# A change to a kernel

A Trainium2 kernel in Tile for eight cores. Each change is traced through the code before it is run; then its result is given, and at the end why.

## The inputs

From the reference program:

~~~python
kernel_name = 'mk_adaln_d1_jaxref_r8_66064e'
~~~

The reference program's inputs, by name, type and shape, before any split over the cores:

~~~text
L0_attn_x: bfloat16 [8, 512, 128]
L0_attn_Wq: bfloat16 [128, 128]
L0_attn_bq: bfloat16 [128]
L0_attn_Wk: bfloat16 [128, 128]
L0_attn_bk: bfloat16 [128]
L0_attn_Wv: bfloat16 [128, 128]
L0_attn_bv: bfloat16 [128]
L0_attn_Wo: bfloat16 [128, 128]
L0_attn_bo: bfloat16 [128]
L0_ffn_gamma: bfloat16 [128]
L0_ffn_beta: bfloat16 [128]
L0_ffn_Wg: bfloat16 [8, 128]
L0_ffn_bg: bfloat16 [8]
L0_ffn_W1: bfloat16 [8, 512, 128]
L0_ffn_b1: bfloat16 [8, 512]
L0_ffn_W2: bfloat16 [8, 128, 512]
L0_ffn_b2: bfloat16 [8, 128]
L0_c: bfloat16 [8, 128]
L0_wmod: bfloat16 [128, 768]
~~~

## The kernel

This version passes the check below.

~~~python
import contextlib
from concourse import mybir
F32 = mybir.dt.float32
BF = mybir.dt.bfloat16
ALU = mybir.AluOpType
ACT = mybir.ActivationFunctionType
AX = mybir.AxisListType
ET = mybir.EngineType
def input_shard_spec():
    ax = ("core_a", "core_b", "hbm")
    return {"L0_attn_x": (ax, None, None), "L0_c": (ax, None)}
def kernel(tc, ins, outs):
    nc = tc.nc
    with contextlib.ExitStack() as ctx:
        ctx.enter_context(tc.manual_schedule(engines={ET.Activation, ET.PE, ET.DVE, ET.Pool, ET.SP}))
        _body(tc, nc, ins, outs[0], ctx)
def _body(tc, nc, ins, out, ctx):
    V, S, G, T, SP = nc.vector, nc.scalar, nc.gpsimd, nc.tensor, nc.sync
    P, J, D, H, E, DF = 128, 4, 128, 16, 8, 512
    s = float((8 ** 0.5) ** (-0.25))
    cp = ctx.enter_context(tc.tile_pool(name="const", bufs=1))
    wp = ctx.enter_context(tc.tile_pool(name="work", bufs=1))
    gp = ctx.enter_context(tc.tile_pool(name="gel", bufs=7))
    ph = ctx.enter_context(tc.psum_pool(name="ph", bufs=3))
    pt = ctx.enter_context(tc.psum_pool(name="pt", bufs=2))
    py = ctx.enter_context(tc.psum_pool(name="py", bufs=3))
    def c(shape, dt, name):
        return cp.tile(shape, dt, name=name)
    def w_(shape, dt, name):
        return wp.tile(shape, dt, name=name)
    S.preload_act_table_set("natural_log_exp_and_others")
    x = c([P, J, D], BF, "x")
    SP.dma_start(out=x[:], in_=ins["L0_attn_x"][0].rearrange("(p j) d -> p j d", p=P))
    ccol = c([P, 1], BF, "ccol")
    gam = c([P, 2], BF, "gam")
    wmod = c([P, 6, D], BF, "wmod")
    wqv = c([P, 2, D], BF, "wqv")
    b1 = c([1, E * DF], BF, "b1")
    with nc.allow_non_contiguous_dma(reason="128 element columns"):
        S.dma_start(out=ccol[:], in_=ins["L0_c"].rearrange("o d -> d o"))
        S.dma_start(out=wmod[:], in_=ins["L0_wmod"].rearrange("d (k f) -> d k f", k=6))
        SP.dma_start(out=wqv[:, 0, :], in_=ins["L0_attn_Wq"][:, :])
        SP.dma_start(out=wqv[:, 1, :], in_=ins["L0_attn_Wv"][:, :])
        SP.dma_start(out=gam[:, 0:1], in_=ins["L0_ffn_gamma"].rearrange("(d o) -> d o", o=1))
        SP.dma_start(out=gam[:, 1:2], in_=ins["L0_ffn_beta"].rearrange("(d o) -> d o", o=1))
        SP.dma_start(out=b1[:], in_=ins["L0_ffn_b1"].rearrange("(o e) f -> o (e f)", o=1))
    w1t = c([P, 1, E * DF], BF, "w1t")
    SP.dma_start_transpose(out=w1t[:], in_=ins["L0_ffn_W1"].rearrange("e f d -> (e f) d"))
    wo = c([P, D], BF, "wo")
    SP.dma_start(out=wo[:], in_=ins["L0_attn_Wo"][:, :])
    bo = c([1, D], BF, "bo")
    SP.dma_start(out=bo[:], in_=ins["L0_attn_bo"][None, :])
    wg = c([E, D], BF, "wg")
    SP.dma_start(out=wg[:], in_=ins["L0_ffn_Wg"][:, :])
    bg = c([1, E], BF, "bg")
    SP.dma_start(out=bg[:], in_=ins["L0_ffn_bg"][None, :])
    b2 = c([E, D], BF, "b2")
    SP.dma_start(out=b2[:], in_=ins["L0_ffn_b2"][:, :])
    w2t = c([P, 4, E * D], BF, "w2t")
    SP.dma_start_transpose(out=w2t[:], in_=ins["L0_ffn_W2"].rearrange("e d f -> (e d) f"))
    bqv = c([P, 2, D], BF, "bqv")
    G.memset(bqv[:], 0.0)
    G.dma_start(out=bqv[0:1, 0, :], in_=ins["L0_attn_bq"][None, :])
    G.dma_start(out=bqv[0:1, 1, :], in_=ins["L0_attn_bv"][None, :])
    ident = c([P, P], BF, "ident")
    G.memset(ident[:], 0.0)
    G.affine_select(out=ident[:], in_=ident[:], compare_op=ALU.not_equal, fill=1.0, base=0,
                    pattern=[[-1, P]], channel_multiplier=1)
    drop = c([P, P], BF, "drop")
    G.affine_select(out=drop[:], in_=ident[:], compare_op=ALU.not_equal, fill=-1.0, base=-127,
                    pattern=[[0, P]], channel_multiplier=1)
    mask = c([P, H, 8], BF, "mask")
    G.memset(mask[:], s * s)
    G.affine_select(out=mask[:], in_=mask[:], compare_op=ALU.is_ge, fill=0.0, base=0,
                    pattern=[[-8, H], [0, 8]], channel_multiplier=1)
    G.affine_select(out=mask[:], in_=mask[:], compare_op=ALU.is_ge, fill=0.0, base=7,
                    pattern=[[8, H], [0, 8]], channel_multiplier=-1)
    half = c([P, 64], F32, "half")
    G.memset(half[:], -0.5)
    ones = c([P, P], BF, "ones")
    V.memset(ones[:], 1.0)
    negs = c([P, P], BF, "negs")
    V.memset(negs[:], -1.0)
    epst = c([P, 1], F32, "epst")
    V.memset(epst[:], 1e-5)
    elast = c([1, P], BF, "elast")
    V.memset(elast[:], 0.0)
    V.memset(elast[:, P - 1:P], 1.0)
    xn3 = w_([P, J, D], BF, "xn3")
    V.memset(xn3[:, :, D - 1:D], 1.0)
    def warm(n):
        dps = py.tile([P, 4, P], F32, name="dps", tag="y")
        for _ in range(n):
            T.matmul(dps[:], lhsT=ones[:], rhs=ones[:].unsqueeze(1).to_broadcast([P, 4, P]), start=True, stop=True)
    def rstd_act(var_ap, n, name):
        ln = w_([P, n], F32, name + "ln")
        S.activation(out=ln[:], in_=var_ap, func=ACT.Ln, bias=epst[:])
        r = w_([P, n], F32, name + "rs")
        S.activation(out=r[:], in_=ln[:], func=ACT.Exp, scale=-0.5)
        return r
    def rstd_of(var_ap, n, name):
        r = w_([P, n], F32, name + "rs")
        G.tensor_scalar_add(r[:], var_ap, 1e-5)
        G.tensor_tensor(out=r[:], in0=r[:], in1=half[:, 0:n], op=ALU.pow)
        return r
    st1 = w_([P, J, 6], F32, "st1")
    mv1 = w_([P, J, 2], F32, "mv1")
    xn1 = w_([P, J, D], BF, "xn1")
    h1t = w_([P, J, P], BF, "h1t")
    en = w_([P, 1], F32, "en")
    S.activation(out=en[:], in_=ccol[:], func=ACT.Exp, scale=-1.0)
    V.bn_stats(out=st1[:, 0, :], in_=x[:, 0, :])
    V.bn_stats(out=st1[:, 1, :], in_=x[:, 1, :])
    V.tensor_scalar_add(en[:], en[:], 1.0)
    V.bn_aggr(out=mv1[:, 0, :], in_=st1[:, 0, :])
    V.bn_aggr(out=mv1[:, 1, :], in_=st1[:, 1, :])
    V.reciprocal(en[:], en[:])
    V.bn_stats(out=st1[:, 2, :], in_=x[:, 2, :])
    sil = w_([P, 1], F32, "sil")
    V.tensor_tensor(out=sil[:], in0=en[:], in1=ccol[:], op=ALU.mult)
    V.bn_stats(out=st1[:, 3, :], in_=x[:, 3, :])
    shl = w_([P, 2], BF, "shl")
    V.tensor_copy(out=shl[:, 0:1], in_=sil[:])
    V.bn_aggr(out=mv1[:, 2, :], in_=st1[:, 2, :])
    V.bn_aggr(out=mv1[:, 3, :], in_=st1[:, 3, :])
    V.tensor_tensor(out=shl[:, 1:2], in0=sil[:], in1=shl[:, 0:1], op=ALU.subtract)
    r1 = [rstd_act(mv1[:, 2 * h:2 * h + 2, 1], 2, "l1%d" % h) for h in range(2)]
    warm(8)
    mcol_ps = pt.tile([P, 2], F32, name="mcol_ps", tag="t")
    for k in range(2):
        for i in range(2):
            T.matmul(mcol_ps[:, k:k + 1], lhsT=wmod[:, k, :], rhs=shl[:, i:i + 1], start=(i == 0), stop=(i == 1))
    def ln1(hf):
        h1_ps = pt.tile([P, 2, P], BF, name="h1_ps", tag="t")
        for i, j in enumerate((2 * hf, 2 * hf + 1)):
            V.tensor_scalar(out=xn1[:, j, :], in0=x[:, j, :], scalar1=mv1[:, j, 0:1], scalar2=r1[hf][:, i:i + 1],
                            op0=ALU.subtract, op1=ALU.mult)
            T.transpose(h1_ps[:, i, :], xn1[:, j, :], ident[:])
        return h1_ps
    h1a = ln1(0)
    mcol = w_([P, 2], F32, "mcol")
    V.tensor_copy(out=mcol[:, 0:1], in_=mcol_ps[:, 0:1])
    V.tensor_scalar_add(mcol[:, 1:2], mcol_ps[:, 1:2], 1.0)
    h1b = ln1(1)
    V.tensor_scalar(out=h1t[:, 0:2, :], in0=h1a[:], scalar1=mcol[:, 1:2], scalar2=mcol[:, 0:1],
                    op0=ALU.mult, op1=ALU.add)
    S.activation(out=h1t[:, 2:4, :], in_=h1b[:], func=ACT.Identity, scale=mcol[:, 1:2], bias=mcol[:, 0:1])
    q_ps = []
    for hf in range(2):
        qp = ph.tile([P, 2, 2, D], F32, name="qp", tag="h")
        q_ps.append(qp)
        T.matmul(qp[:], lhsT=ones[:], rhs=bqv[:].unsqueeze(1).to_broadcast([P, 2, 2, D]), start=True, stop=False)
    for hf in range(2):
        for i in range(2):
            T.matmul(q_ps[hf][:, i], lhsT=h1t[:, 2 * hf + i, :], rhs=wqv[:], start=False, stop=(i == 1))
    sbc = w_([P, 2, P], BF, "sbc")
    for i in range(2):
        V.tensor_copy(out=sbc[:, i, :], in_=shl[:, i:i + 1].to_broadcast([P, P]))
    gamf = c([P, 2], F32, "gamf")
    V.tensor_copy(out=gamf[:], in_=gam[:])
    R = c([P, P], BF, "R")
    V.tensor_scalar_mul(R[:], drop[:], gamf[:, 0:1])
    V.tensor_copy(out=R[:, P - 1:P], in_=gam[:, 1:2])
    w1f = c([P, E, DF], BF, "w1f")
    def fold_w1(ex):
        fp = ph.tile([P, DF], F32, name="fp", tag="h")
        T.matmul(fp[:], lhsT=R[:], rhs=w1t[:, 0, ex * DF:(ex + 1) * DF], start=True, stop=False)
        T.matmul(fp[:], lhsT=elast[:], rhs=b1[:, ex * DF:(ex + 1) * DF], start=False, stop=True)
        S.copy(out=w1f[:, ex, :], in_=fp[:])
    mrow_ps = py.tile([P, 4, D], F32, name="mrow_ps", tag="y")
    for i in range(2):
        T.matmul(mrow_ps[:], lhsT=sbc[:, i, :], rhs=wmod[:, 2:6, :], start=(i == 0), stop=(i == 1))
    warm(1)
    v = w_([P, J, D], BF, "v")
    qs = w_([P, J, H, 8], BF, "qs")
    qt = w_([P, J, P], BF, "qt")
    mneg = w_([P, 2], F32, "mneg")
    mr = c([P, 4, D], F32, "mr")
    qmax = w_([P, J, H], F32, "qmax")
    qd = w_([P, J, H, 8], F32, "qd")
    e = w_([P, J, H, 8], BF, "e")
    es = w_([P, J, H], F32, "es")
    hs = [slice(0, 2), slice(2, 4)]
    B4 = [P, 2, H, 8]
    for hf in range(2):
        q5 = q_ps[hf][:, :, 0, :].rearrange("p j (h c) -> p j h c", c=8)
        V.tensor_reduce(out=qmax[:, hs[hf]], in_=q5, axis=AX.X, op=ALU.max)
    for hf in range(2):
        q5 = q_ps[hf][:, :, 0, :].rearrange("p j (h c) -> p j h c", c=8)
        V.tensor_tensor(out=qd[:, hs[hf]], in0=q5, in1=qmax[:, hs[hf]].unsqueeze(3).to_broadcast(B4), op=ALU.subtract)
        if hf == 0:
            S.copy(out=mr[:, 0, :], in_=mrow_ps[:, 0, :])
        S.activation(out=e[:, hs[hf]], in_=qd[:, hs[hf]], func=ACT.Exp)
    for hf in range(2):
        S.copy(out=v[:, hs[hf], :], in_=q_ps[hf][:, :, 1, :])
    S.copy(out=mr[:, 1:4, :], in_=mrow_ps[:, 1:4, :])
    qsf = qs[:].rearrange("p j h c -> p j (h c)")
    V.tensor_reduce(out=es[:, hs[0]], in_=e[:, hs[0]], axis=AX.X, op=ALU.add)
    V.reciprocal(es[:, hs[0]], es[:, hs[0]])
    V.tensor_reduce(out=es[:, hs[1]], in_=e[:, hs[1]], axis=AX.X, op=ALU.add)
    V.tensor_tensor(out=qs[:, hs[0]], in0=e[:, hs[0]], in1=es[:, hs[0]].unsqueeze(3).to_broadcast(B4), op=ALU.mult)
    V.reciprocal(es[:, hs[1]], es[:, hs[1]])
    V.tensor_tensor(out=qs[:, hs[1]], in0=e[:, hs[1]], in1=es[:, hs[1]].unsqueeze(3).to_broadcast(B4), op=ALU.mult)
    fold_w1(0)
    warm(1)
    fold_w1(1)
    warm(1)
    kin_ps = py.tile([P, J, D], F32, name="kin_ps", tag="y")
    qtps = []
    for hf in range(2):
        qtp = pt.tile([P, 2, P], BF, name="qtp", tag="t")
        for i in range(2):
            T.transpose(qtp[:, i, :], qsf[:, 2 * hf + i, :], ident[:])
        V.tensor_reduce(out=mneg[:, hf:hf + 1], in_=qtp[:], axis=AX.XY, op=ALU.max)
        qtps.append(qtp)
        if hf == 0:
            fold_w1(2)
    T.matmul(kin_ps[:], lhsT=ident[:], rhs=qsf, start=True, stop=False)
    fold_w1(3)
    gt = c([P, 4, D], F32, "gt")
    gates = c([P, 2, D], F32, "gates")
    wog = c([P, D], BF, "wog")
    bog = c([P, D], BF, "bog")
    G.memset(bog[:], 0.0)
    def gate(i, k):
        g = mr[:, k, :]
        G.tensor_scalar(out=gt[:, 2 + i, :], in0=g, scalar1=0.0, scalar2=2.0, op0=ALU.is_ge, op1=ALU.mult)
        G.tensor_scalar_add(gt[:, 2 + i, :], gt[:, 2 + i, :], -1.0)
        G.tensor_tensor(out=gt[:, i, :], in0=gt[:, 2 + i, :], in1=g, op=ALU.mult)
        G.tensor_scalar_max(gt[:, i, :], gt[:, i, :], 0.25)
        G.tensor_tensor(out=gates[:, i, :], in0=gt[:, 2 + i, :], in1=gt[:, i, :], op=ALU.mult)
    gate(0, 0)
    G.tensor_tensor(out=wog[:], in0=wo[:], in1=gates[:, 0, :], op=ALU.mult)
    G.tensor_tensor(out=bog[0:1, :], in0=bo[:], in1=gates[0:1, 0, :], op=ALU.mult)
    G.tensor_scalar_add(mr[:, 2, :], mr[:, 2, :], 1.0)
    gate(1, 3)
    mbc = w_([P, P], BF, "mbc")
    V.scalar_tensor_tensor(out=mbc[:], in0=mneg[:, 0:1].to_broadcast([P, P]), scalar=mneg[:, 1:2], in1=negs[:],
                           op0=ALU.max, op1=ALU.mult)
    T.matmul(kin_ps[:], lhsT=mbc[:], rhs=ident[:].unsqueeze(1).to_broadcast([P, J, D]), start=False, stop=True)
    ek = w_([P, J, D], BF, "ek")
    S.activation(out=ek[:], in_=kin_ps[:], func=ACT.Exp, scale=s)
    for hf in range(2):
        S.copy(out=qt[:, hs[hf], :], in_=qtps[hf][:])
    warm(1)
    x1_ps = []
    for hf in range(2):
        xp = py.tile([P, 2, D], F32, name="xp", tag="y")
        x1_ps.append(xp)
        T.matmul(xp[:], lhsT=ident[:], rhs=x[:, hs[hf], :], start=True, stop=False)
        T.matmul(xp[:], lhsT=ones[:], rhs=bog[:].unsqueeze(1).to_broadcast([P, 2, D]), start=False, stop=False)
        if hf == 0:
            ct_ps = ph.tile([P, P], F32, name="ct_ps", tag="h")
            sum_ps = pt.tile([P, 1], F32, name="sum_ps", tag="t")
            for j in range(J):
                T.matmul(ct_ps[:], lhsT=v[:, j, :], rhs=ek[:, j, :], start=(j == 0), stop=(j == J - 1))
            for j in range(J):
                T.matmul(sum_ps[:], lhsT=ek[:, j, :], rhs=ones[:, 0:1], start=(j == 0), stop=(j == J - 1))
    fold_w1(4)
    ct = w_([P, P], BF, "ct")
    V.tensor_tensor(out=ct[:], in0=ct_ps[:], in1=mask[:].rearrange("p h c -> p (h c)"), op=ALU.mult)
    rk = w_([P, 1], F32, "rk")
    V.reciprocal(rk[:], sum_ps[:])
    m_ps = ph.tile([P, D], F32, name="m_ps", tag="h")
    T.matmul(m_ps[:], lhsT=ct[:], rhs=wog[:], start=True, stop=True)
    fold_w1(5)
    mm = w_([P, D], BF, "mm")
    V.tensor_scalar_mul(mm[:], m_ps[:], rk[:])
    for j in range(J):
        T.matmul(x1_ps[j // 2][:, j % 2, :], lhsT=qt[:, j, :], rhs=mm[:], start=False, stop=(j % 2 == 1))
    wgt_ps = pt.tile([P, E], BF, name="wgt_ps", tag="t")
    T.transpose(wgt_ps[:], wg[:], ident[0:E, 0:E])
    wgt = c([P, E], BF, "wgt")
    S.copy(out=wgt[:], in_=wgt_ps[:])
    wgf_ps = pt.tile([P, E], F32, name="wgf_ps", tag="t")
    T.matmul(wgf_ps[:], lhsT=R[:], rhs=wgt[:], start=True, stop=False)
    T.matmul(wgf_ps[:], lhsT=elast[:], rhs=bg[:], start=False, stop=True)
    wghl = c([P, 2, E], BF, "wghl")
    S.copy(out=wghl[:, 0, :], in_=wgf_ps[:])
    st2 = w_([P, J, 6], F32, "st2")
    mv2 = w_([P, J, 2], F32, "mv2")
    st3 = w_([P, J, 6], F32, "st3")
    mv3 = w_([P, J, 2], F32, "mv3")
    t1 = w_([P, J, D], F32, "t1")
    h2 = w_([P, J, D], F32, "h2")
    x1s = w_([P, J, D], F32, "x1s")
    xft = w_([P, J, P], BF, "xft")
    def X1(j):
        return x1_ps[j // 2][:, j % 2, :]
    def bn(j, st, mv, src):
        V.bn_stats(out=st[:, j, :], in_=src)
    def T1(j):
        V.scalar_tensor_tensor(out=t1[:, j, :], in0=X1(j), scalar=mv2[:, j, 0:1], in1=mr[:, 2, :],
                               op0=ALU.subtract, op1=ALU.mult)
    def H2(j):
        V.scalar_tensor_tensor(out=h2[:, j, :], in0=t1[:, j, :], scalar=r2[j], in1=mr[:, 1, :],
                               op0=ALU.mult, op1=ALU.add)
    def XN3(j):
        V.tensor_scalar(out=xn3[:, j, 0:D - 1], in0=h2[:, j, 0:D - 1], scalar1=mv3[:, j, 0:1],
                        scalar2=r3[j], op0=ALU.subtract, op1=ALU.mult)
    def AG(j, mv, st):
        V.bn_aggr(out=mv[:, j, :], in_=st[:, j, :])
    r2 = [None] * J
    r3 = [None] * J
    def R2(j, f):
        r = f(mv2[:, j:j + 2, 1], 2, "r2%d" % j)
        r2[j], r2[j + 1] = r[:, 0:1], r[:, 1:2]
    def R3(j, n, f):
        r = f(mv3[:, j:j + n, 1], n, "r3%d" % j)
        for k in range(n):
            r3[j + k] = r[:, k:k + 1]
    def B2(j):
        bn(j, st2, mv2, X1(j))
    def B3(j):
        bn(j, st3, mv3, h2[:, j, :])
    def XFT(j, eng=None):
        xf_ps = pt.tile([P, P], BF, name="xf_ps", tag="t")
        T.transpose(xf_ps[:], xn3[:, j, :], ident[:])
        if eng is V:
            V.tensor_copy(out=xft[:, j, :], in_=xf_ps[:])
        else:
            S.copy(out=xft[:, j, :], in_=xf_ps[:])
    B2(0)
    B2(1)
    AG(0, mv2, st2)
    AG(1, mv2, st2)
    R2(0, rstd_act)
    T1(0)
    B2(2)
    B2(3)
    S.copy(out=x1s[:, 0:2, :], in_=x1_ps[0][:])
    H2(0)
    AG(2, mv2, st2)
    B3(0)
    AG(3, mv2, st2)
    R2(2, rstd_of)
    AG(0, mv3, st3)
    R3(0, 1, rstd_act)
    S.preload_act_table(ACT.Gelu)
    fold_w1(6)
    fold_w1(7)
    S.copy(out=x1s[:, 2:4, :], in_=x1_ps[1][:])
    warm(2)
    T1(1)
    H2(1)
    XN3(0)
    B3(1)
    XFT(0, V)
    AG(1, mv3, st3)
    R3(1, 1, rstd_of)
    V.tensor_tensor(out=wghl[:, 1, :], in0=wgf_ps[:], in1=wghl[:, 0, :], op=ALU.subtract)
    w2g = c([P, 4, 2, D], BF, "w2g")
    w2v = w2t[:].rearrange("p f (e d) -> p f e d", e=E)
    late = [lambda: T1(2), lambda: H2(2), lambda: XN3(1), lambda: T1(3), lambda: H2(3)]
    later = [lambda: B3(2), lambda: B3(3), lambda: (AG(2, mv3, st3), AG(3, mv3, st3), R3(2, 2, rstd_of)),
             lambda: XN3(2), lambda: XN3(3)]
    def weave(steps, other):
        for k, st in enumerate(steps):
            st()
            if other and k % 2 == 0:
                other.pop(0)()
    w = w_([P, J, E], F32, "w")
    mine = w_([P, J, D], BF, "mine")
    def logits(j, n):
        lg = pt.tile([P, n, E], F32, name="lg_ps", tag="t")
        for i in range(n):
            for k in range(2):
                T.matmul(lg[:, i, :], lhsT=xft[:, j + i, :], rhs=wghl[:, k, :], start=(k == 0), stop=(k == 1))
        return lg
    def gating(hf, n, lg):
        h = slice(hf, hf + n)
        n3 = [P, n, E]
        t8, ld, sel, th, dn, pe = [w_(n3, F32, "%s%d" % (k, hf)) for k in ("t8", "ld", "sel", "th", "dn", "pe")]
        zs = w_([P, n, 2], F32, "zs%d" % hf)
        den = w_([P, n], F32, "den%d" % hf)
        return [
            lambda: [V.max(out=t8[:, i, :], in_=lg[:, i, :]) for i in range(n)],
            lambda: (V.tensor_tensor(out=ld[:], in0=lg[:], in1=t8[:, :, 0:1].to_broadcast(n3), op=ALU.subtract),
                     S.activation(out=th[:], in_=ld[:], func=ACT.Tanh, scale=0.5)),
            lambda: V.tensor_tensor(out=sel[:], in0=lg[:], in1=t8[:, :, 1:2].to_broadcast(n3), op=ALU.is_ge),
            lambda: V.tensor_scalar(out=dn[:], in0=th[:], scalar1=-1.0, scalar2=1.0, op0=ALU.mult, op1=ALU.add),
            lambda: V.reciprocal(dn[:], dn[:]),
            lambda: V.scalar_tensor_tensor(out=pe[:], in0=th[:], scalar=1.0, in1=dn[:], op0=ALU.add, op1=ALU.mult),
            lambda: V.tensor_reduce(out=zs[:, :, 0], in_=pe[:], axis=AX.X, op=ALU.add),
            lambda: V.tensor_tensor(out=pe[:], in0=pe[:], in1=sel[:], op=ALU.mult),
            lambda: V.tensor_reduce(out=zs[:, :, 1], in_=pe[:], axis=AX.X, op=ALU.add),
            lambda: V.scalar_tensor_tensor(out=den[:], in0=zs[:, :, 0], scalar=1e-8, in1=zs[:, :, 1], op0=ALU.mult,
                                           op1=ALU.add),
            lambda: V.reciprocal(den[:], den[:]),
            lambda: V.tensor_tensor(out=w[:, h, :], in0=pe[:], in1=den[:].unsqueeze(2).to_broadcast(n3), op=ALU.mult),
        ]
    def bias2(j, n):
        wb = w_([P, n, E], BF, "wb%d" % j)
        V.tensor_copy(out=wb[:], in_=w[:, j:j + n, :])
        wt_ps = pt.tile([E, n, P], BF, name="wt_ps", tag="t")
        for i in range(n):
            T.transpose(wt_ps[:, i, :], wb[:, i, :], ident[:])
        wt = w_([E, n, P], BF, "wt%d" % j)
        V.tensor_copy(out=wt[:], in_=wt_ps[:])
        return wt
    def bias2_add(j, n, wt):
        ab_ps = pt.tile([P, n, D], F32, name="ab_ps", tag="t")
        for i in range(n):
            T.matmul(ab_ps[:, i, :], lhsT=wt[:, i, :], rhs=b2[:], start=True, stop=True)
        V.tensor_tensor(out=h2[:, j:j + n, :], in0=ab_ps[:], in1=h2[:, j:j + n, :], op=ALU.add)
        for i in range(n):
            resid(j + i)
    gs = {}
    acc = w_([P, J, D], F32, "acc")
    def up(n):
        j, ex = divmod(n, E)
        hps = ph.tile([P, 4, P], F32, name="hps", tag="h")
        for f in range(4):
            T.matmul(hps[:, f, :], lhsT=w1f[:, ex, f * P:(f + 1) * P], rhs=xft[:, j, :], start=True, stop=True)
        gs[n] = gp.tile([P, 4, P], BF, name="g")
        S.activation(out=gs[n][:], in_=hps[:], func=ACT.Gelu)
    def down(n):
        j, ex = divmod(n, E)
        yps = py.tile([P, D], F32, name="yps", tag="y")
        for f in range(4):
            T.matmul(yps[:], lhsT=gs[n][:, f, :], rhs=w2v[:, f, ex, :] if ex < E - 2 else w2g[:, f, ex - E + 2, :],
                     start=(f == 0), stop=(f == 3))
        if ex == 0:
            V.tensor_scalar_mul(acc[:, j, :], yps[:], w[:, j, 0:1])
        else:
            dst = mine if ex == E - 1 else acc
            V.scalar_tensor_tensor(out=dst[:, j, :], in0=yps[:], scalar=w[:, j, ex:ex + 1], in1=acc[:, j, :],
                                   op0=ALU.mult, op1=ALU.add)
        if ex == E - 3:
            eng = V if j == J - 1 else G
            eng.tensor_tensor(out=acc[:, j, :], in0=acc[:, j, :], in1=gates[:, 1, :], op=ALU.mult)
            eng.tensor_tensor(out=acc[:, j, :], in0=acc[:, j, :], in1=x1s[:, j, :], op=ALU.add)
    def resid(j):
        G.tensor_tensor(out=h2[:, j, :], in0=h2[:, j, :], in1=gates[:, 1, :], op=ALU.mult)
        G.tensor_tensor(out=x1s[:, j, :], in0=x1s[:, j, :], in1=h2[:, j, :], op=ALU.add)
    N = J * E
    LOOK = 4
    every = [w_([P, 8, D], BF, "every%d" % j) for j in range(J)]
    dq = []
    def run(k):
        for _ in range(k):
            if dq:
                dq.pop(0)()
    wts = {}
    for n in range(N + LOOK):
        if n == 4:
            XFT(1)
        if n == 9:
            XFT(2)
            XFT(3)
        if n < N:
            up(n)
        if n == 0:
            weave(gating(0, 1, logits(0, 1)), late)
            dq += later
        if n == 4:
            run(9)
            dq += gating(1, 1, logits(1, 1))
        if n in (5, 6, 7):
            run(4)
        if n == 10:
            run(99)
            dq += gating(2, 2, logits(2, 2))
        if n in (11, 12, 13, 14):
            run(3)
        if n == 4:
            for k in range(2):
                G.tensor_tensor(out=w2g[:, :, k, :], in0=w2v[:, :, E - 2 + k, :],
                                in1=gates[:, 1, :].unsqueeze(1).to_broadcast([P, 4, D]), op=ALU.mult)
        for k, j, cnt in ((5, 0, 1), (12, 1, 1), (19, 2, 2)):
            if n == k:
                wts[j] = bias2(j, cnt)
            if n == k + 2:
                bias2_add(j, cnt, wts[j])
        if n >= LOOK:
            down(n - LOOK)
            if n < 6:
                run(2)
    with tc.collective(replica_groups=[list(range(8))], shared_outs=[t[:] for t in every], sems=J) as cc:
        for j in range(J):
            cc.remote_dma_broadcast_einops(every[j][:], mine[:, j, :], remote_sem=cc.sems[j], repeat="R p f -> S p R f")
            cc.wait_inc(cc.sems[j], 16, acquire=[every[j][:]])
    ov = out.rearrange("r (p j) d -> p j r d", p=P)
    for j in range(J):
        SP.dma_start(out=ov[:, j], in_=every[j][:])
~~~

## The check

Each version is built for the chip and then run in the instruction-level simulator with its race detector on. The run must end, and the outputs must be finite and agree with the reference within bounds. A version can fail by a data race, a semaphore race, a deadlock, NaN or inf, wrong values, a read of memory that it has not written, or a refusal by the build. The simulator fills memory that was never written with NaN and refuses most reads of bytes that still belong to an earlier tile. Tile gives a tile its slot at its first write; tiles of one tag take their slots in the order in which the code first writes them, while other ready work may be reordered; a deadlock over slots is found when the kernel is built. The race detector takes semaphore waits and drains, with what follows from them, as order. Queue order serves between TensorE's matmuls and transposes, except in the row-tile case below; on another engine it does not order a compute instruction's write after an earlier compute instruction's read, whatever the distance. It also counts as data races, when nothing orders them, two engines on one PSUM bank and 32-partition quadrant, reads included; two matmuls from different row tiles of one tiling mode into one bank and quadrant; and two Pool instructions in which different Q7 cores both read or both write the same 16 partitions, the cores being counted from each operand's start partition. A wait on an engine's compute instruction covers its earlier compute instructions. Most reads of SBUF or PSUM bytes last written under another tensor's name are refused, padding included.

## Change 1, to the kernel above

~~~diff
--- before.py
+++ after.py
@@ -202,9 +202,17 @@
     V.reciprocal(es[:, hs[1]], es[:, hs[1]])
     V.tensor_tensor(out=qs[:, hs[1]], in0=e[:, hs[1]], in1=es[:, hs[1]].unsqueeze(3).to_broadcast(B4), op=ALU.mult)
     fold_w1(0)
-    warm(1)
+    warm(2)
+    wgt_ps = pt.tile([P, E], BF, name="wgt_ps", tag="t")
+    T.transpose(wgt_ps[:], wg[:], ident[0:E, 0:E])
+    wgt = c([P, E], BF, "wgt")
+    S.copy(out=wgt[:], in_=wgt_ps[:])
+    wgf_ps = pt.tile([P, E], F32, name="wgf_ps", tag="t")
+    T.matmul(wgf_ps[:], lhsT=R[:], rhs=wgt[:], start=True, stop=False)
+    T.matmul(wgf_ps[:], lhsT=elast[:], rhs=bg[:], start=False, stop=True)
+    wghl = c([P, 2, E], BF, "wghl")
+    S.copy(out=wghl[:, 0, :], in_=wgf_ps[:])
     fold_w1(1)
-    warm(1)
     kin_ps = py.tile([P, J, D], F32, name="kin_ps", tag="y")
     qtps = []
     for hf in range(2):
@@ -234,6 +242,9 @@
     G.tensor_tensor(out=bog[0:1, :], in0=bo[:], in1=gates[0:1, 0, :], op=ALU.mult)
     G.tensor_scalar_add(mr[:, 2, :], mr[:, 2, :], 1.0)
     gate(1, 3)
+    wgf = c([P, E], F32, "wgf")
+    S.copy(out=wgf[:], in_=wgf_ps[:])
+    G.tensor_tensor(out=wghl[:, 1, :], in0=wgf[:], in1=wghl[:, 0, :], op=ALU.subtract)
     mbc = w_([P, P], BF, "mbc")
     V.scalar_tensor_tensor(out=mbc[:], in0=mneg[:, 0:1].to_broadcast([P, P]), scalar=mneg[:, 1:2], in1=negs[:],
                            op0=ALU.max, op1=ALU.mult)
@@ -242,7 +253,7 @@
     S.activation(out=ek[:], in_=kin_ps[:], func=ACT.Exp, scale=s)
     for hf in range(2):
         S.copy(out=qt[:, hs[hf], :], in_=qtps[hf][:])
-    warm(1)
+    warm(2)
     x1_ps = []
     for hf in range(2):
         xp = py.tile([P, 2, D], F32, name="xp", tag="y")
@@ -268,15 +279,7 @@
     V.tensor_scalar_mul(mm[:], m_ps[:], rk[:])
     for j in range(J):
         T.matmul(x1_ps[j // 2][:, j % 2, :], lhsT=qt[:, j, :], rhs=mm[:], start=False, stop=(j % 2 == 1))
-    wgt_ps = pt.tile([P, E], BF, name="wgt_ps", tag="t")
-    T.transpose(wgt_ps[:], wg[:], ident[0:E, 0:E])
-    wgt = c([P, E], BF, "wgt")
-    S.copy(out=wgt[:], in_=wgt_ps[:])
-    wgf_ps = pt.tile([P, E], F32, name="wgf_ps", tag="t")
-    T.matmul(wgf_ps[:], lhsT=R[:], rhs=wgt[:], start=True, stop=False)
-    T.matmul(wgf_ps[:], lhsT=elast[:], rhs=bg[:], start=False, stop=True)
-    wghl = c([P, 2, E], BF, "wghl")
-    S.copy(out=wghl[:, 0, :], in_=wgf_ps[:])
+    warm(2)
     st2 = w_([P, J, 6], F32, "st2")
     mv2 = w_([P, J, 2], F32, "mv2")
     st3 = w_([P, J, 6], F32, "st3")
@@ -335,12 +338,10 @@
     AG(3, mv2, st2)
     R2(2, rstd_of)
     AG(0, mv3, st3)
+    fold_w1(6)
     R3(0, 1, rstd_act)
     S.preload_act_table(ACT.Gelu)
-    fold_w1(6)
-    fold_w1(7)
-    S.copy(out=x1s[:, 2:4, :], in_=x1_ps[1][:])
-    warm(2)
+    warm(4)
     T1(1)
     H2(1)
     XN3(0)
@@ -348,16 +349,15 @@
     XFT(0, V)
     AG(1, mv3, st3)
     R3(1, 1, rstd_of)
-    V.tensor_tensor(out=wghl[:, 1, :], in0=wgf_ps[:], in1=wghl[:, 0, :], op=ALU.subtract)
     w2g = c([P, 4, 2, D], BF, "w2g")
     w2v = w2t[:].rearrange("p f (e d) -> p f e d", e=E)
-    late = [lambda: T1(2), lambda: H2(2), lambda: XN3(1), lambda: T1(3), lambda: H2(3)]
-    later = [lambda: B3(2), lambda: B3(3), lambda: (AG(2, mv3, st3), AG(3, mv3, st3), R3(2, 2, rstd_of)),
-             lambda: XN3(2), lambda: XN3(3)]
+    late = [lambda: T1(2), lambda: XN3(1)]
+    later = [lambda: T1(3), lambda: H2(2), lambda: H2(3), lambda: B3(2), lambda: B3(3),
+             lambda: (AG(2, mv3, st3), AG(3, mv3, st3), R3(2, 2, rstd_of))]
     def weave(steps, other):
         for k, st in enumerate(steps):
             st()
-            if other and k % 2 == 0:
+            if other and k in (4, 6):
                 other.pop(0)()
     w = w_([P, J, E], F32, "w")
     mine = w_([P, J, D], BF, "mine")
@@ -416,20 +416,24 @@
         S.activation(out=gs[n][:], in_=hps[:], func=ACT.Gelu)
     def down(n):
         j, ex = divmod(n, E)
+        last = j == J - 1
         yps = py.tile([P, D], F32, name="yps", tag="y")
         for f in range(4):
-            T.matmul(yps[:], lhsT=gs[n][:, f, :], rhs=w2v[:, f, ex, :] if ex < E - 2 else w2g[:, f, ex - E + 2, :],
+            T.matmul(yps[:], lhsT=gs[n][:, f, :],
+                     rhs=w2g[:, f, ex - E + 2, :] if last and ex >= E - 2 else w2v[:, f, ex, :],
                      start=(f == 0), stop=(f == 3))
         if ex == 0:
             V.tensor_scalar_mul(acc[:, j, :], yps[:], w[:, j, 0:1])
         else:
-            dst = mine if ex == E - 1 else acc
+            dst = mine if last and ex == E - 1 else acc
             V.scalar_tensor_tensor(out=dst[:, j, :], in0=yps[:], scalar=w[:, j, ex:ex + 1], in1=acc[:, j, :],
                                    op0=ALU.mult, op1=ALU.add)
-        if ex == E - 3:
-            eng = V if j == J - 1 else G
-            eng.tensor_tensor(out=acc[:, j, :], in0=acc[:, j, :], in1=gates[:, 1, :], op=ALU.mult)
-            eng.tensor_tensor(out=acc[:, j, :], in0=acc[:, j, :], in1=x1s[:, j, :], op=ALU.add)
+        if last and ex == E - 3:
+            V.tensor_tensor(out=acc[:, j, :], in0=acc[:, j, :], in1=gates[:, 1, :], op=ALU.mult)
+            V.tensor_tensor(out=acc[:, j, :], in0=acc[:, j, :], in1=x1s[:, j, :], op=ALU.add)
+        if not last and ex == E - 1:
+            G.tensor_tensor(out=acc[:, j, :], in0=acc[:, j, :], in1=gates[:, 1, :], op=ALU.mult)
+            G.tensor_tensor(out=mine[:, j, :], in0=acc[:, j, :], in1=x1s[:, j, :], op=ALU.add)
     def resid(j):
         G.tensor_tensor(out=h2[:, j, :], in0=h2[:, j, :], in1=gates[:, 1, :], op=ALU.mult)
         G.tensor_tensor(out=x1s[:, j, :], in0=x1s[:, j, :], in1=h2[:, j, :], op=ALU.add)
@@ -443,39 +447,45 @@
                 dq.pop(0)()
     wts = {}
     for n in range(N + LOOK):
-        if n == 4:
+        if n == 1:
+            fold_w1(7)
+            S.copy(out=x1s[:, 2:4, :], in_=x1_ps[1][:])
+        if n == 5:
             XFT(1)
-        if n == 9:
+        if n == 12:
             XFT(2)
             XFT(3)
         if n < N:
             up(n)
         if n == 0:
             weave(gating(0, 1, logits(0, 1)), late)
+        if n == 5:
             dq += later
-        if n == 4:
-            run(9)
-            dq += gating(1, 1, logits(1, 1))
-        if n in (5, 6, 7):
-            run(4)
-        if n == 10:
+        if n == 6:
+            g1 = gating(1, 1, logits(1, 1))
+            for k in range(len(later) - 1, -1, -1):
+                g1.insert(k, later[k])
+            g1 = [z for pair in zip(g1[0:0], g1[0:0]) for z in pair] + g1
+            dq = g1
+        if n == 11:
+            dq += [lambda: XN3(2), lambda: XN3(3)]
             run(99)
+        if n == 13:
             dq += gating(2, 2, logits(2, 2))
-        if n in (11, 12, 13, 14):
-            run(3)
-        if n == 4:
+        if n == 14:
             for k in range(2):
                 G.tensor_tensor(out=w2g[:, :, k, :], in0=w2v[:, :, E - 2 + k, :],
                                 in1=gates[:, 1, :].unsqueeze(1).to_broadcast([P, 4, D]), op=ALU.mult)
-        for k, j, cnt in ((5, 0, 1), (12, 1, 1), (19, 2, 2)):
+        if n == 19:
+            run(99)
+        for k, j, cnt in ((9, 0, 1), (14, 1, 1), (22, 2, 2)):
             if n == k:
                 wts[j] = bias2(j, cnt)
             if n == k + 2:
                 bias2_add(j, cnt, wts[j])
         if n >= LOOK:
             down(n - LOOK)
-            if n < 6:
-                run(2)
+            run(3 if n < 11 else 2)
     with tc.collective(replica_groups=[list(range(8))], shared_outs=[t[:] for t in every], sems=J) as cc:
         for j in range(J):
             cc.remote_dma_broadcast_einops(every[j][:], mine[:, j, :], remote_sem=cc.sems[j], repeat="R p f -> S p R f")
~~~

### Trace

1. Hunks in diff order.
   - After `fold_w1(0)`: `warm(1)` becomes `warm(2)`. The gate-weight block moves here: `wgt_ps` and `wgf_ps` (pool `pt`, tag "t", 2 slots), `wgt`, and `wghl[:, 0]`. The `warm(1)` after `fold_w1(1)` goes.
   - After `gate(1, 3)`: new SBUF tile `wgf` [128,8] F32, an S copy from `wgf_ps`, and a G subtract into `wghl[:, 1]`.
   - After the `qt` copies: `warm(2)`.
   - After the x1 matmuls: the old gate block goes and `warm(2)` comes (tag "y", 3 slots).
   - `fold_w1(6)` moves ahead of `R3(0, ...)`. `fold_w1(7)` and the `x1s[:, 2:4]` copy leave for the loop. `warm(4)`.
   - The V subtract from `wgf_ps` goes. `late`, `later` and `weave` are re-cut.
   - `down`: tiles j<3 use `w2v` and apply the gate at ex=7; only j=3 uses `w2g`.
   - Loop: new trip numbers for XFT, gating, `w2g` and bias2, and `dq` is rebuilt at n=6.

2. Operands of the moved block. `wg`, `bg`, `R`, `elast` and `ident` are all written in code above the new position. `wgt_ps` is BF from a BF transpose. `wgf_ps` is F32. The G subtract reads `wgf` and `wghl`, both SBUF, so the Trainium skill's rule that GpSimd cannot touch PSUM is kept. `wgf` is written by `S.copy(out=wgf[:], in_=wgf_ps[:])` before G reads it. Legal.

3. Slots of tag "t", in first-write order: mcol_ps, h1a, h1b, wgt_ps, wgf_ps, qtp(0), qtp(1), sum_ps. Call the slots A and B.
   - mcol_ps A, h1a B.
   - h1b takes A after the two V reads of mcol_ps.
   - wgt_ps takes B after V writes `h1t[:, 0:2]`.
   - wgf_ps takes A after S writes `h1t[:, 2:4]`.
   - qtp(0) takes B after `S.copy(out=wgt[:], in_=wgt_ps[:])`, which stands directly ahead.
   Up to here each release is earlier in code than the write that needs it.

4. Which slot can qtp(1) take? B holds qtp(0), whose last reader is `S.copy(out=qt[:, hs[hf], :], in_=qtps[hf][:])`, after `ek`. A holds wgf_ps, whose last reader is now `S.copy(out=wgf[:], in_=wgf_ps[:])`, after `gate(1, 3)`. Both releases are later in the code than the qtp(1) transposes.

5. Can either release still run first?
   - Through B: the `qt` copy follows `ek` on S. `ek` needs the last kin matmul, which needs `mbc`, which reads `mneg[:, 1:2]`, the reduction of qtp(1). That is a circle by data alone.
   - Through A: the `wgf` copy needs only the wgf_ps matmuls, so by data it is ready early. What stands ahead of it on S?

6. S order from the moved block: copy wgt, copy `wghl[:, 0]`, fold_w1(1) copy, fold_w1(2) copy (inside `if hf == 0`), fold_w1(3) copy, copy wgf, `ek`, the qt copies. PE order: wgf matmuls, fold_w1(1), qtp(0) transposes, fold_w1(2), qtp(1) transposes, the first kin matmul, fold_w1(3), the last kin matmul.
   - The fold_w1(3) copy on S reads `fp` of fold_w1(3), written by PE after the qtp(1) transposes.
   - The copy of wgf stands behind that copy on S.
   - The qtp(1) transposes wait for the copy of wgf.
   In written order that closes: PE qtp(1) → S wgf → S fold_w1(3) → PE fold_w1(3) → PE qtp(1).

7. Could the queues be rearranged so that `S.copy(out=wgf...)` goes before the fold_w1(3) copy, or fold_w1(3) on PE before qtp(1)? The kernel opens with `tc.manual_schedule(engines={ET.Activation, ET.PE, ET.DVE, ET.Pool, ET.SP})`, naming both Activation and PE, which reads as keeping the written order on them. The Trainium skill's PSUM page calls the ScalarE queue strict FIFO and says that matmuls start and complete in program order; only LDWEIGHTS is pulled ahead. So the chip itself does not break the circle. The one escape is a scheduler that reorders despite the manual schedule; its code is not printed.

8. Did the version before have this shape? There qtp(0) and qtp(1) took the slots of mcol_ps, h1a or h1b, all read above. wgt_ps and wgf_ps came after sum_ps, and the late V read of wgf_ps had only `xf_ps` of `XFT(0, V)` beside it, which is one slot each. No circle there.

9. Tag "y" with the new warm calls: before the x1 matmuls end, kin_ps is released by `ek`; xp(0) and xp(1) hold two slots and each dps takes the third, with no reader to wait for. In the loop `x1_ps[1]` is held until the last `T1(3)` at n=6, leaving two slots for yps at n=4 and 5, since `x1_ps[0]` ends at `T1(1)`. This closes.

10. Loop, first trips. n=0: the weave of 12 gating steps pops T1(2) at k=4 and XN3(1) at k=6. n=1: `fold_w1(7)`, ahead of `up(7)` at n=7. n=5: XFT(1) after XN3(1); `dq += later` gives 6 steps, and `run(3)` takes T1(3), H2(2), H2(3). n=6: is work lost by `dq = g1`? The inserts run from k=5 down to 0, giving L0 g0 L1 g1 ... L5 g5 ... g11, 18 steps with all of `later` again. The first three are repeated from unchanged `x1_ps[1]`, `mv2` and `mr`, so they give the same values. `x1_ps[1]` lives to its last access.

11. Middle and last trips. n=6 to 10 run 15 of the 18 steps; n=11 appends XN3(2), XN3(3) and `run(99)` finishes, before down(8) at n=12 reads `w[:, 1]`. XFT(2) and XFT(3) come at n=12, up(16) at n=16. logits(2,2) at n=13 is last read by step g2 at n=14, with wt_ps in the other slot. `run(99)` at n=19 precedes down(16) at n=20. bias2_add at 11, 16 and 24 precedes the reads of `x1s` at n=11 (down 7), 19 (down 15), 27 (down 23) and 33 (down 29). `w2g` from n=14 is first read at n=34. Every `mine[:, j]` is written: by G for j<3, by V for j=3. Values hold.

12. Weighing: the arithmetic and the loop trips hold. The slot circle of step 6 is met first and follows from written order on two engines under the manual schedule, with no timing in it. The forecast is that qtp(1) never gets a slot, and the deadlock is reported when the kernel is built. The remaining doubt is whether S may advance the wgf copy.

Verdict before the run: it deadlocks (chance of passing: 10 in 100).

### Result

The version deadlocked.

~~~text
concourse.bass_interp.DeadlockException: Deadlock detected!
Tile qtp_307 (needed by I-308, InstMatmult from kernel.py::221) is waiting for a slot of tag 't' of pool 'pt' (bufs=2); all of that tag's slots are held by qtp_299, wgf_ps_289.
If the tiles on a line above must be live at the same time, raise bufs= for their tag or give some of them another tag.
Core 0, ins I-309, InstMatmult from kernel.py::221 deadlocked waiting for instruction I-308, InstMatmult from kernel.py::221 to start in instruction I-309
Core 0, ins I-310, InstTensorReduce from kernel.py::222 deadlocked waiting for instruction I-309, InstMatmult from kernel.py::221 to complete in instruction I-310
Core 0, ins I-310, InstTensorReduce from kernel.py::222 deadlocked waiting for instruction I-308, InstMatmult from kernel.py::221 to complete in instruction I-310
Core 0, ins I-311, InstMatmult from kernel.py::226 deadlocked waiting for instruction I-309, InstMatmult from kernel.py::221 to start in instruction I-311
Core 0, ins I-313, InstMatmult from kernel.py::167 deadlocked waiting for instruction I-311, InstMatmult from kernel.py::226 to start in instruction I-313
Core 0, ins I-314, InstMatmult from kernel.py::168 deadlocked waiting for instruction I-313, InstMatmult from kernel.py::167 to start in instruction I-314
Core 0, ins I-315, InstTensorCopy from kernel.py::169 deadlocked waiting for instruction I-314, InstMatmult from kernel.py::168 to complete in instruction I-315
Core 0, ins I-335, InstTensorCopy from kernel.py::246 deadlocked waiting for instruction I-315, InstTensorCopy from kernel.py::169 to start in instruction I-335
Core 0, ins I-336, InstTensorTensor from kernel.py::247 deadlocked waiting for instruction I-335, InstTensorCopy from kernel.py::246 to complete in instruction I-336
Core 0, ins I-338, InstTensorScalarPtr from kernel.py::249 deadlocked waiting for instruction I-310, InstTensorReduc
~~~

## Trying a fix

Step 6 found this circle. I-308 writes qtp_307 while qtp_299 and wgf_ps_289 hold both slots; I-335, the `wgf` copy, waits behind fold copy I-315, which needs I-308 through I-313 and I-314. The repair here is to free wgf_ps before qtp(1), beside its other reader.

~~~diff
--- before.py
+++ after.py
@@ -213,4 +213,6 @@
     wghl = c([P, 2, E], BF, "wghl")
     S.copy(out=wghl[:, 0, :], in_=wgf_ps[:])
+    wgf = c([P, E], F32, "wgf")
+    S.copy(out=wgf[:], in_=wgf_ps[:])
     fold_w1(1)
     kin_ps = py.tile([P, J, D], F32, name="kin_ps", tag="y")
@@ -243,6 +245,4 @@
     G.tensor_scalar_add(mr[:, 2, :], mr[:, 2, :], 1.0)
     gate(1, 3)
-    wgf = c([P, E], F32, "wgf")
-    S.copy(out=wgf[:], in_=wgf_ps[:])
     G.tensor_tensor(out=wghl[:, 1, :], in0=wgf[:], in1=wghl[:, 0, :], op=ALU.subtract)
     mbc = w_([P, P], BF, "mbc")
~~~

The `wgf` copy now needs only the wgf_ps matmuls and stands on S ahead of the fold_w1(1) copy, so qtp(1) gets its slot without waiting for later work. GpSimd still reads SBUF only, and no space is added. The recounted slots of tags "t", "h" and "y" in the loop close, and the rebuilt `dq` keeps all steps. The main risk is a later fault that the deadlock hid. Chance of passing: 88 in 100.

The patched version passed the check.

The pass confirms that freeing `wgf_ps` ahead of `fold_w1(1)` breaks the circle, and the check found no second fault behind it; the patched version was not run on a chip. The patch cures the fault for the check and keeps the moved block and the loop changes. It gives up only the late place of the `wgf` copy on S. The hunks were run together, so none is proven alone.

## Why change 1 failed

The deciding rule comes from the message and the code: a tag's slot is free only after its holder's last access, and PE and S kept their written order here.

Before the change, `wgt_ps` and `wgf_ps` were first written after `sum_ps`, so both `qtp` tiles took slots whose readers, the two writes of `h1t`, stand early in the code.

On a chip. The build stops while the instructions are being ordered, so no program exists and nothing reaches a chip.

The trace in hindsight. The trace's forecast of a deadlock was right, by the right cause. Step 6 decided it, with step 4 naming both holders.

Step 3 is false in "directly ahead": the `wgf_ps` matmuls, the `wghl[:, 0, :]` copy and `fold_w1(1)` stand between the `wgt` copy and the first `qtp`, though the release is still earlier in the code.

Step 5 is false in "a circle by data alone": the first `qt` copy reads only the first `qtp`, so by data it is ready early, and only the written order of S holds it behind `ek`. Its conclusion stands, since S kept that order.

Step 10's recount holds: 6 `later` steps are queued, `run(3)` takes three, and `dq = g1` restores all, 6 + 12 = 18. The patched version keeps that repeat and passed, so the repeated steps do no harm in the check.

The result settles step 7's doubt about reordering: S did not advance the `wgf` copy.

To carry over. When a PSUM tile is allocated earlier in a two-slot tag, find its last read and check that nothing ahead of that read on its engine depends on a later tile of the same tag that can get no other slot.
